# Layer 0 inverse square roots (degree factor and layer norm) moved to Ln and Exp on the Scalar engine

A Trainium2 kernel in raw Bass, reviewed for correctness before it was run.

## The reference

~~~python
import numpy as np
import jax
import jax.numpy as jnp
def _softmax(x, axis=-1):
    return jax.nn.softmax(x, axis=axis)
def _gelu(x):
    return jax.nn.gelu(x, approximate=True)
def _silu(x):
    return jax.nn.silu(x)
def _sigmoid(x):
    return jax.nn.sigmoid(x)
def _layernorm(x, axis=-1, eps=1e-05):
    m = jnp.mean(x, axis=axis, keepdims=True)
    v = jnp.var(x, axis=axis, keepdims=True)
    return (x - m) / jnp.sqrt(v + eps)
def _scatter_add(tgt, idx, src, axis=0):
    return tgt.at[idx].add(src)
def _segment_sum(src, seg, n):
    return jax.ops.segment_sum(src, seg, n)
kernel_name = 'mk_gnn_resnorm_d4_gnn_r32_118aaa'
def setup_inputs(seed: int=0):
    np.random.seed(seed)
    _w = jnp.asarray
    def _rec_inputs():
        import jax
        import jax.numpy as jnp
        _gk = jax.random.key(seed)
        x = -0.0001006 + 1 * jax.random.normal(jax.random.fold_in(_gk, 1), (50000, 96), jnp.float32)
        src = jax.random.randint(jax.random.fold_in(_gk, 2), (50000,), 0, 50000, jnp.int32)
        dst = jax.random.randint(jax.random.fold_in(_gk, 3), (50000,), 0, 50000, jnp.int32)
        _o = jnp.argsort(dst, stable=True)
        src = src[_o]
        dst = dst[_o]
        edge_attr_32 = 0.000196303 + 1.00016 * jax.random.normal(jax.random.fold_in(_gk, 12), (50000, 32), jnp.float32)
        return (x, src, dst, edge_attr_32)
    x, src, dst, edge_attr_32 = _rec_inputs()
    def _L0_gnn_setup():
        import jax, jax.numpy as jnp
        import numpy as np
        N_NODES = 50000
        N_EDGES = 25000
        D_FEAT = 96
        OUT_DIM = 96
        key = jax.random.key(seed)
        k1, k2, k3, k4 = jax.random.split(key, 4)
        x = jax.random.normal(k1, (N_NODES, D_FEAT), dtype=jnp.float32)
        W = jax.random.normal(k2, (D_FEAT, OUT_DIM), dtype=jnp.float32) / np.sqrt(D_FEAT)
        b = jnp.zeros((OUT_DIM,), dtype=jnp.float32)
        src = jax.random.randint(k3, (N_EDGES,), 0, N_NODES, dtype=jnp.int64)
        dst = jax.random.randint(k4, (N_EDGES,), 0, N_NODES, dtype=jnp.int64)
        return {'x': x, 'W': W, 'b': b, 'src': src, 'dst': dst}
    _L0_gnn_all = _L0_gnn_setup()
    _L0_gnn_in = {k: v for k, v in _L0_gnn_all.items() if k in ('W', 'b')}
    del _L0_gnn_all
    def _L1_gnn_setup():
        import jax, jax.numpy as jnp
        import numpy as np
        N, E = (50000, 25000)
        DIN = DOUT = 96
        DE = 32
        def _egnn_conv(x, src, dst, edge_attr, W_msg, W_edge, W_root, b):
            msg = x[src] @ W_msg + edge_attr @ W_edge
            agg = jax.ops.segment_max(msg, dst, num_segments=x.shape[0])
            agg = jnp.where(jnp.isneginf(agg), 0.0, agg)
            return agg + x @ W_root + b
        key = jax.random.key(seed)
        ks = jax.random.split(key, 10)
        rn = lambda k, sh, sc: jax.random.normal(k, sh, jnp.float32) * sc
        return {'X': rn(ks[0], (N, DIN), 1.0), 'edge_index': jax.random.randint(ks[1], (2, E), 0, N, jnp.int32), 'edge_attr': rn(ks[2], (E, DE), 1.0), 'W1_msg': rn(ks[3], (DIN, DOUT), DIN ** (-0.5)), 'W1_edge': rn(ks[4], (DE, DOUT), DE ** (-0.5)), 'W1_root': rn(ks[5], (DIN, DOUT), DIN ** (-0.5)), 'b1': jnp.zeros((DOUT,), jnp.float32), 'W2_msg': rn(ks[6], (DOUT, DOUT), DOUT ** (-0.5)), 'W2_edge': rn(ks[7], (DE, DOUT), DE ** (-0.5)), 'W2_root': rn(ks[8], (DOUT, DOUT), DOUT ** (-0.5)), 'b2': jnp.zeros((DOUT,), jnp.float32)}
    _L1_gnn_all = _L1_gnn_setup()
    _L1_gnn_in = {k: v for k, v in _L1_gnn_all.items() if k in ('W1_msg', 'W1_edge', 'W1_root', 'b1', 'W2_msg', 'W2_edge', 'W2_root', 'b2')}
    del _L1_gnn_all
    def _L2_gnn_setup():
        import jax, jax.numpy as jnp
        import numpy as np
        EPS = 1e-07
        BETA = 1.0
        key = jax.random.key(seed)
        k1, k2, k3, k4 = jax.random.split(key, 4)
        N, E, D_IN, D_OUT = (50000, 25000, 96, 96)
        feat = jax.random.normal(k1, (N, D_IN), dtype=jnp.float32)
        src = jax.random.randint(k2, (E,), 0, N, dtype=jnp.int32)
        dst = jax.random.randint(k3, (E,), 0, N, dtype=jnp.int32)
        W = jax.random.normal(k4, (D_IN, D_OUT), dtype=jnp.float32) / np.sqrt(D_IN)
        b = jnp.zeros((D_OUT,), dtype=jnp.float32)
        return {'feat': feat, 'src': src, 'dst': dst, 'W': W, 'b': b}
    _L2_gnn_all = _L2_gnn_setup()
    _L2_gnn_in = {k: v for k, v in _L2_gnn_all.items() if k in ('W', 'b')}
    del _L2_gnn_all
    def _L3_gnn_setup():
        import jax, jax.numpy as jnp
        import numpy as np
        N_NODES = 50000
        N_EDGES = 25000
        D_IN = 96
        D_OUT = 96
        NEG_SLOPE = 0.2
        key = jax.random.key(seed)
        k1, k2, k3, k4, k5 = jax.random.split(key, 5)
        x = jax.random.normal(k1, (N_NODES, D_IN), dtype=jnp.float32)
        W = jax.random.normal(k2, (D_IN, D_OUT), dtype=jnp.float32) * (1.0 / np.sqrt(D_IN))
        att_src = jax.random.normal(k3, (D_OUT,), dtype=jnp.float32) * 0.1
        att_dst = jax.random.normal(k4, (D_OUT,), dtype=jnp.float32) * 0.1
        bias = jnp.zeros((D_OUT,), dtype=jnp.float32)
        edge_index = jax.random.randint(k5, (2, N_EDGES), 0, N_NODES, dtype=jnp.int64)
        return {'x': x, 'W': W, 'att_src': att_src, 'att_dst': att_dst, 'bias': bias, 'edge_index': edge_index}
    _L3_gnn_all = _L3_gnn_setup()
    _L3_gnn_in = {k: v for k, v in _L3_gnn_all.items() if k in ('W', 'att_src', 'att_dst', 'bias')}
    del _L3_gnn_all
    return {'x': x, 'src': src, 'dst': dst, 'edge_attr_32': edge_attr_32, 'L0_gnn_W': _L0_gnn_in['W'], 'L0_gnn_b': _L0_gnn_in['b'], 'L1_gnn_W1_msg': _L1_gnn_in['W1_msg'], 'L1_gnn_W1_edge': _L1_gnn_in['W1_edge'], 'L1_gnn_W1_root': _L1_gnn_in['W1_root'], 'L1_gnn_b1': _L1_gnn_in['b1'], 'L1_gnn_W2_msg': _L1_gnn_in['W2_msg'], 'L1_gnn_W2_edge': _L1_gnn_in['W2_edge'], 'L1_gnn_W2_root': _L1_gnn_in['W2_root'], 'L1_gnn_b2': _L1_gnn_in['b2'], 'L2_gnn_W': _L2_gnn_in['W'], 'L2_gnn_b': _L2_gnn_in['b'], 'L3_gnn_W': _L3_gnn_in['W'], 'L3_gnn_att_src': _L3_gnn_in['att_src'], 'L3_gnn_att_dst': _L3_gnn_in['att_dst'], 'L3_gnn_bias': _L3_gnn_in['bias']}
def reference(x, src, dst, edge_attr_32, L0_gnn_W, L0_gnn_b, L1_gnn_W1_msg, L1_gnn_W1_edge, L1_gnn_W1_root, L1_gnn_b1, L1_gnn_W2_msg, L1_gnn_W2_edge, L1_gnn_W2_root, L1_gnn_b2, L2_gnn_W, L2_gnn_b, L3_gnn_W, L3_gnn_att_src, L3_gnn_att_dst, L3_gnn_bias):
    import jax
    import jax.numpy as jnp
    def _L0_gnn_ref(x, W, b, src, dst):
        import jax, jax.numpy as jnp
        import numpy as np
        N_NODES = 50000
        N_EDGES = 25000
        D_FEAT = 96
        OUT_DIM = 96
        ones = jnp.ones(src.shape[0], dtype=x.dtype)
        deg_out = jax.ops.segment_sum(ones, src, num_segments=N_NODES)
        deg_in = jax.ops.segment_sum(ones, dst, num_segments=N_NODES)
        inv_sqrt_out = jnp.where(deg_out > 0, jax.lax.rsqrt(deg_out), 0.0)
        inv_sqrt_in = jnp.where(deg_in > 0, jax.lax.rsqrt(deg_in), 0.0)
        h = x @ W
        coef = inv_sqrt_out[src] * inv_sqrt_in[dst]
        msg = h[src] * coef[:, None]
        agg = jax.ops.segment_sum(msg, dst, num_segments=N_NODES)
        return agg + b
    def _L1_gnn_ref(X, edge_index, edge_attr, W1_msg, W1_edge, W1_root, b1, W2_msg, W2_edge, W2_root, b2):
        import jax, jax.numpy as jnp
        import numpy as np
        N, E = (50000, 25000)
        DIN = DOUT = 96
        DE = 32
        def _egnn_conv(x, src, dst, edge_attr, W_msg, W_edge, W_root, b):
            msg = x[src] @ W_msg + edge_attr @ W_edge
            agg = jax.ops.segment_max(msg, dst, num_segments=x.shape[0])
            agg = jnp.where(jnp.isneginf(agg), 0.0, agg)
            return agg + x @ W_root + b
        src, dst = (edge_index[0], edge_index[1])
        c1 = jax.nn.leaky_relu(_egnn_conv(X, src, dst, edge_attr, W1_msg, W1_edge, W1_root, b1))
        c2 = jax.nn.leaky_relu(_egnn_conv(c1, src, dst, edge_attr, W2_msg, W2_edge, W2_root, b2))
        return c2
    def _L2_gnn_ref(feat, src, dst, W, b):
        import jax, jax.numpy as jnp
        import numpy as np
        EPS = 1e-07
        BETA = 1.0
        N = feat.shape[0]
        m = jax.nn.relu(feat[src]) + EPS
        logits = BETA * m
        seg_max = jax.ops.segment_max(logits, dst, num_segments=N)
        ex = jnp.exp(logits - seg_max[dst])
        denom = jax.ops.segment_sum(ex, dst, num_segments=N)
        a = ex / denom[dst]
        msg = jax.ops.segment_sum(a * m, dst, num_segments=N)
        feats = feat + msg
        return feats @ W + b
    def _L3_gnn_ref(x, W, att_src, att_dst, bias, edge_index):
        import jax, jax.numpy as jnp
        import numpy as np
        N_NODES = 50000
        N_EDGES = 25000
        D_IN = 96
        D_OUT = 96
        NEG_SLOPE = 0.2
        N = x.shape[0]
        h = x @ W
        loops = jnp.arange(N, dtype=edge_index.dtype)
        src = jnp.concatenate([edge_index[0], loops])
        dst = jnp.concatenate([edge_index[1], loops])
        a_src = h @ att_src
        a_dst = h @ att_dst
        e = jax.nn.leaky_relu(a_src[src] + a_dst[dst], NEG_SLOPE)
        m = jax.ops.segment_max(e, dst, num_segments=N)
        e = jnp.exp(e - m[dst])
        denom = jax.ops.segment_sum(e, dst, num_segments=N)
        alpha = e / (denom[dst] + 1e-16)
        out = jax.ops.segment_sum(h[src] * alpha[:, None], dst, num_segments=N)
        return jnp.tanh(out + bias)
    edge_index = jnp.stack([src, dst])
    x = _layernorm(x + _L0_gnn_ref(x, L0_gnn_W, L0_gnn_b, src, dst), axis=-1)
    x = _layernorm(x + _L1_gnn_ref(x, edge_index, edge_attr_32, L1_gnn_W1_msg, L1_gnn_W1_edge, L1_gnn_W1_root, L1_gnn_b1, L1_gnn_W2_msg, L1_gnn_W2_edge, L1_gnn_W2_root, L1_gnn_b2), axis=-1)
    x = _layernorm(x + _L2_gnn_ref(x, src, dst, L2_gnn_W, L2_gnn_b), axis=-1)
    x = _layernorm(x + _L3_gnn_ref(x, L3_gnn_W, L3_gnn_att_src, L3_gnn_att_dst, L3_gnn_bias, edge_index), axis=-1)
    return x
_drawn_inputs = setup_inputs
def setup_inputs(seed=0):
    import zlib
    import numpy as np
    out = dict(_drawn_inputs(seed))
    spreads = {'L0_gnn_b': (0.0, 0.1),
     'L1_gnn_b1': (0.0, 0.1),
     'L1_gnn_b2': (0.0, 0.1),
     'L2_gnn_b': (0.0, 0.1),
     'L3_gnn_bias': (0.0, 0.1)}
    factors = {}
    for name, (base, spread) in spreads.items():
        noise = np.random.default_rng([zlib.crc32(name.encode()), seed]).standard_normal(out[name].shape)
        drawn = base * np.exp(spread * noise) if base else spread * noise
        out[name] = jnp.asarray(drawn.astype(out[name].dtype))
    for name, factor in factors.items():
        out[name] = (out[name] * factor).astype(out[name].dtype)
    return out
~~~

## The kernel before

This version passed the check below.

Parts that the change does not touch are left out, as marked.

~~~python
import numpy as np
import concourse.bass as bass
from concourse import mybir
from contextlib import ExitStack
F32 = mybir.dt.float32
I32 = mybir.dt.int32
F16 = mybir.dt.float16
ALU = mybir.AluOpType
ACT = mybir.ActivationFunctionType
D = 96
DE = 32
Q = 8
N_NODES = 50000
N_EDGES = 50000
RAW = 8
LATE = 43
K = 391
KP = K + K % 2
NP = 128 * K
EP = NP
NCH = (K + Q - 1) // Q
FIX = K
TR = EP + 128
YW = D + 2
COUNT, ROW = D, D + 1
BITS = 9
BIG = 1.0e38
FAR = 1 << 20
WHOLE = 1.5 * (1 << 23)
LN_EPS = 1e-5
MSG_EPS = 1e-7
LEAK = 0.01
LEAK_ATT = 0.2
LATE_COL = (NCH - 1) * Q
# ... lines 35 to 37 left out
class Stage(ExitStack):
# ... lines 39 to 41 left out
    def sem(self, name):
        self.sems.append(self.enter_context(self.nc.semaphore(name)))
# ... lines 44 to 53 left out
STARTS = [b * Q for b in range(NCH - 1)] + [NCH * Q - 8, NCH * Q - 4, K, K + 1]
NL = len(STARTS) - 2
# ... lines 56 to 118 left out
def split(dve, v, hi, lo, t, ti):
# ... lines 120 to 129 left out
    return dve.scalar_tensor_tensor(lo, hi, float(-K), v, ALU.mult, ALU.add)
def norm_stats(dve, tile_of, n, st, mv, u, done):
    for q in range(n):
        dve.bn_stats(st[:, q, :], tile_of(q))
    dve.drain()
    for q in range(n):
        last = dve.bn_aggr(mv[:, u, q, :], st[:, q, :])
    last.then_inc(done, 1)
def norm_shift(dve, mv, rstd, shift, u, n, done):
    dve.scalar_tensor_tensor(shift[:, u, 0:n], mv[:, u, 0:n, 0], -1.0, rstd[:, u, 0:n],
                             ALU.mult, ALU.mult).then_inc(done, 1)
def norm_apply(act, tile_of, out_of, rstd, shift, u, n):
    for q in range(n):
        last = act.activation(out_of(q), tile_of(q), ACT.Identity, bias=shift[:, u, q:q + 1],
                              scale=rstd[:, u, q:q + 1])
    return last
def segment_kernel(nc, x, src_k, dst_ext, dst_before, starts, edge_k, W0, b0, W1m, W1e, W1r, b1, W2m, W2e, W2r, b2,
                   Wg, bg, Wa, att, ba, out):
    ctx = ExitStack()
    with ctx:
        def sb(name, shape, dt=F32):
            return ctx.enter_context(nc.sbuf_tensor(name, shape, dt))
        def sem(name):
            return ctx.enter_context(nc.semaphore(name))
        dram = lambda name, shape: nc.dram_tensor(name, shape, F32).ap()
# ... lines 155 to 173 left out
        k.pid_k = sb("pid_k", [128, 1])
        k.eps = sb("eps", [128, 1])
        k.msg_eps = sb("msg_eps", [128, 1])
        k.src = sb("src", [128, K], I32)
# ... lines 178 to 206 left out
def numbering(nc, k, stage, src_k, dst_ext, x, xraw):
    exact = lambda c: 4 if c % 5 == 1 else 3
    ctx = ExitStack()
    with ctx:
        def sb(name, shape, dt=F32):
            return ctx.enter_context(nc.sbuf_tensor("nu_" + name, shape, dt))
        def ps(name):
            return ctx.enter_context(nc.psum_tensor("nu_" + name, [128, 512], F32))
# ... lines 215 to 239 left out
        E = sb("E", [128, K])
        raw = sb("raw", [128, RAW, Q, D])
        psC, psU, psO = ps("psC"), ps("psU"), ps("psO")
        table = nc.dram_tensor("nu_table", (NP + K, 1), F32).ap()
# ... lines 244 to 312 left out
        def _(dve):
            dve.memset(k.eps[:, :], LN_EPS)
            dve.memset(k.msg_eps[:, :], MSG_EPS)
            dve.wait_ge(k.dst_in, 32)
# ... lines 317 to 392 left out
        def _(act):
            act.wait_ge(consts, 7)
            act.wait_ge(keyed, 1)
            for c in range(NCH):
                if c >= 2:
                    act.wait_ge(tallied, c - 1)
                for q in range(exact(c), tiles(c)):
                    made = act.activation(hot_lo[:, c % 2, q, :], k.iota_lo[:, :], ACT.Sign,
                                          bias=from_lo[:, c * Q + q:c * Q + q + 1])
                made.then_inc(upto_ready, 1)
        @block.tensor
# ... lines 404 to 419 left out
def entry(nc, k, stage, x, dst_before, starts, xs):
    RING = 8
    HOT = 4
    NHOT = (K + HOT - 1) // HOT
    YRING = 4
    HELD_BACK = 36
    TILES = RAW * Q
    GROUPS = TILES // HOT
    LOOKS = 3
    ctx = ExitStack()
    with ctx:
        def sb(name, shape, dt=F32):
            return ctx.enter_context(nc.sbuf_tensor("en_" + name, shape, dt))
        def ps(name, banks=1):
            return ctx.enter_context(nc.psum_tensor("en_" + name, [128, banks * 512], F32))
# ... lines 435 to 492 left out
        floored = sem("floored")
        rooted = sem("rooted")
        placed_rows = sem("placed_rows")
        x_in = [sem(f"x_in{u}") for u in range(YRING)]
# ... lines 497 to 540 left out
        def _(dve):
# ... lines 542 to 615 left out
            def look(n):
                i, tile = n // TILES, n % TILES
                dve.wait_ge(spread, n + 1)
                dve.scalar_tensor_tensor(picked[:, n % LOOKS, 0:K], k.iota_lo[:, 0:K], s_lo[:, tile:tile + 1], psL[n % 2][:, 0:K],
                                         ALU.is_equal, ALU.mult, accum_out=found[:, i, tile:tile + 1])\
                   .then_inc(looked, 1)
            dve.memset(y[:, :, :, COUNT:COUNT + 1], 1.0)
            dve.scalar_tensor_tensor(k.hrow[:, :], k.pid[:, :], float(LATE_COL), dcol[:, :], ALU.mult, ALU.add)
            dve.scalar_tensor_tensor(k.carry_from[:, :], ends[:, 0, :], k.dstf[:, K - 1:K], k.before[:, :],
# ... lines 625 to 642 left out
            write_table(0, s_hi[:, :])
            dve.wait_ge(rooted, 1)
            dve.reciprocal(factor, inv_out[:, :])
            dve.wait_ge(tallied, NHOT + 1)
            dve.reciprocal(t[:, 0:K], psB[:, 0:K])
            dve.drain()
            dve.tensor_tensor(t[:, 0:K], t[:, 0:K], psA[:, 0:K], ALU.mult)
# ... lines 650 to 668 left out
            dve.wait_ge(raw_rooted, 1)
            dve.reciprocal(k.raw_factor[:, :], found[:, 0, :])
            dve.tensor_copy(k.src[:, 0:TILES], found[:, 1, :])
        @block.scalar
        def _(act):
            act.wait_ge(keyed, 1)
            for c in range(NHOT + 1):
                u, n = c % 2, hots(c)
                if c < NHOT:
                    if c >= 2:
                        act.wait_ge(s_tallied, c - 1)
                    for q in range(n):
                        made = act.activation(hot_s_lo[:, u, q, :], k.iota_lo[:, :], ACT.Sign,
                                              bias=s_from[:, c * HOT + q:c * HOT + q + 1])
                    made.then_inc(s_signs, 1)
                act.wait_ge(hot, c + 1)
                act.activation(hot_hi_p[:, u, 0:n, :], hot_hi[:, u, 0:n, :], ACT.Copy,
                               scale=k.pid[:, :] if c < NHOT else 128.0).then_inc(weighted_p, 1)
                if c < GROUPS:
                    act.wait_ge(src_turned, c + 1)
                    act.activation(turned_hi[:, c * HOT * 128:(c + 1) * HOT * 128], psT[:, :], ACT.Copy)\
                       .then_inc(src_copied, 1)
            act.wait_ge(floored, 1)
            act.activation(inv_out[:, :], s_hi[:, :], ACT.Sqrt).then_inc(rooted, 1)
            act.wait_ge(placed_rows, 1)
            for c in range(NCH):
# ... lines 695 to 698 left out
                if c == TILES // LOOKS + 4:
                    act.wait_ge(looked, TILES)
                    act.activation(found[:, 0, :], found[:, 0, :], ACT.Sqrt).then_inc(raw_rooted, 1)
        @block.tensor
        def _(pe):
# ... lines 704 to 709 left out
                        if c == 0:
                            pe.wait_ge(ident_ready, 1)
                        else:
                            pe.wait_ge(src_copied, c)
                        for q in range(n):
                            turned = pe.matmul(psT[:, q * 128:(q + 1) * 128], hot_s_hi[:, u, q, :], ident_16[:, :],
                                               start=True, stop=True)
                        turned.then_inc(src_turned, 1)
                    pe.wait_ge(s_signs, c + 1)
                    for q in range(n):
                        done = pe.matmul(psS[:, 0:KP], hot_s_hi[:, u, q, :], hot_s_lo[:, u, q, :],
                                         start=c + q == 0, stop=c * HOT + q == K - 1)
                    done.then_inc(s_tallied, 1)
                pe.wait_ge(weighted_p, c + 1)
                pe.wait_ge(weighted_lo, c + 1)
                for q in range(n):
                    pe.matmul(psA[:, 0:KP], hot_hi_p[:, u, q, :], hot_lo[:, u, q, :], start=first and q == 0, stop=final)
                for q in range(n):
                    done = pe.matmul(psB[:, 0:KP], hot_hi[:, u, q, :], hot_lo[:, u, q, :],
                                     start=first and q == 0, stop=final)
                done.then_inc(tallied, 1)
            pe.wait_ge(src_copied, GROUPS)
            for i in range(2 * TILES):
                if i % TILES == 0:
                    pe.wait_ge(tabled, i // TILES + 1)
                if i >= 2:
                    pe.wait_ge(looked, i - 1)
                tile = i % TILES
                for part in range(2):
                    done = pe.matmul(psL[i % 2][:, 0:KP], turned_hi[:, tile * 128:(tile + 1) * 128],
                                     table[:, i // TILES, part, :], start=part == 0, stop=part == 1)
                done.then_inc(spread, 1)
def layer0(nc, k, stage, old, x, xraw, xs, hist, t1, r1, W0, b0, Wm, Wr, b):
    SLOTS = 4
    HALF = Q // 2
    ctx = ExitStack()
    with ctx:
        def sb(name, shape, dt=F32):
            return ctx.enter_context(nc.sbuf_tensor("l0_" + name, shape, dt))
        def ps(name, banks):
            return ctx.enter_context(nc.psum_tensor("l0_" + name, [128, banks * 512], F32))
        def sem(name):
            return stage.sem("l0_" + name)
        w0 = sb("w0", [D, D])
        b0r = sb("b0r", [128, D])
        no_head = sb("no_head", [128, 1])
        w = sb("w", [D + 1, 2 * D])
        G = sb("G", [128, SLOTS, Q, YW])
        F = sb("F", [128, 1, YW])
        inv = sb("inv", [128, 4, Q])
        st = sb("st", [128, Q, 6])
        mv = sb("mv", [128, 2, Q, 2])
        rstd = sb("rstd", [128, 2, Q])
        shift = sb("shift", [128, 2, Q])
        sT = sb("sT", [D, 2, Q * 128])
        xT = sb("xT", [D + 1, 2, Q * 128])
        tr_out = sb("tr_out", [128, 2, Q, 2 * D])
        psS, psX, psN, psP = ps("psS", 1), ps("psX", 1), ps("psN", 2), ps("psP", 4)
        N = psN[:, :].rearrange("p (q d) -> p q d", q=Q)
        P = psP[:, :].rearrange("p (b d) -> p b d", b=4)
        sums = psN[:, 512:512 + ROW]
        weights = sem("weights")
        gathered = Landed(k, "l0", SLOTS, RAW)
        raw_in = [sem(f"raw_in{s}") for s in range(SLOTS)]
        placed = [k.sem(f"l0_placed{c}") for c in range(LATE, NCH + 1)]
        kept = [sem(f"kept{s}") for s in range(SLOTS)]
        headed = k.sem("l0_headed")
        ready = sem("ready")
        chained = sem("chained")
        linked = sem("linked")
        carried = sem("carried")
        counted = sem("counted")
        turned_s = sem("turned_s")
        copied_s = sem("copied_s")
        mixed = sem("mixed")
        joined = sem("joined")
        measured = sem("measured")
        rooted = sem("rooted")
        factored = sem("factored")
        normed = sem("normed")
        turned_x = sem("turned_x")
        copied_x = sem("copied_x")
        multiplied = sem("multiplied")
        taken = sem("taken")
        stored = [sem(f"stored{u}") for u in range(2)]
        tile = lambda c: place(G, c) if c < NL else F[:, :, :]
        parts = lambda c: [range(a, min(a + HALF, width(c))) for a in range(0, width(c), HALF)]
        LAST = NL + 2
        block = ctx.enter_context(nc.Block())
        @block.sync
        def _(sp):
            clear(sp, old.sems)
            sp.dma_start(w0[:, :], W0).then_inc(weights, 16)
            sp.dma_start(w[0:D, 0:D], Wm).then_inc(weights, 16)
            sp.dma_start(w[0:D, D:2 * D], Wr).then_inc(weights, 16)
            sp.dma_start(w[D:D + 1, D:2 * D], b).then_inc(weights, 16)
            sp.dma_start(b0r[:, :], b0.to_broadcast([128, D])).then_inc(weights, 16)
            raw_rows = xraw.rearrange("(p c q) d -> p c q d", p=128, q=Q)
            def load_raw(c):
                s = c % SLOTS
                if c >= SLOTS:
                    sp.wait_ge(turned_s, fours(c - SLOTS + 1))
                    sp.wait_ge(counted, c - SLOTS + 1)
                    sp.wait_ge(chained, c - SLOTS + 2)
                    sp.wait_ge(kept[s], 16 * (c // SLOTS))
# ... lines 815 to 832 left out
        def _(pool):
# ... lines 834 to 839 left out
            for c in range(RAW, NL):
                s = c % SLOTS
                if SLOTS <= c < NCH:
                    pool.wait_ge(turned_s, fours(c - SLOTS + 1))
                    pool.wait_ge(counted, c - SLOTS + 1)
                    pool.wait_ge(chained, c - SLOTS + 2)
                    pool.wait_ge(kept[s], 16 * (c // SLOTS))
                for q in range(width(c)):
                    at = STARTS[c] + q
                    pool.indirect_dma_start(tile(c)[:, q, :], None, xs,
                                            bass.IndirectOffsetOnAxis(k.src[:, at:at + 1], 0))\
                        .then_inc(gathered.of(c), 16)
            for s in range(SLOTS):
                pool.wait_ge(kept[s], 16 * kept_before(s, SLOTS))
            pool.indirect_dma_start(F[:, 0, :], None, hist, bass.IndirectOffsetOnAxis(k.hrow[:, 0:1], 0))\
                .then_inc(headed, 16)
        @block.vector
        def _(dve):
            dve.memset(w[D:D + 1, 0:D], 0.0)
            dve.memset(xT[D:D + 1, :, :], 1.0).then_inc(ready, 1)
            make_pick(dve, k)
            dve.wait_ge(weights, 80)
            def chain(c):
                S = tile(c)
                if c < RAW:
                    dve.wait_ge(raw_in[c % SLOTS], 16 * (c // SLOTS + 1))
                    dve.memset(S[:, :, COUNT:YW], 1.0)
                    dve.tensor_tensor(S[:, :, 0:D], S[:, :, 0:D],
                                      k.raw_factor[:, span(c)].unsqueeze(2).to_broadcast([128, Q, D]), ALU.mult)
                else:
                    dve.wait_ge(gathered.of(c), gathered.by(c))
                    dve.tensor_copy(k.src[:, span(c)], S[:, :, ROW])
                dve.drain()
                for q in range(width(c)):
                    at = STARTS[c] + q
                    if at:
                        if q and at > 1:
                            dve.wait_ge(linked, links(c, q - 1))
                        before = S[:, q - 1, 0:ROW] if q else tile(c - 1)[:, width(c - 1) - 1, 0:ROW]
                        done = dve.scalar_tensor_tensor(S[:, q, 0:ROW], before, k.cont[:, at:at + 1],
                                                        S[:, q, 0:ROW], ALU.mult, ALU.add)
                        done.then_inc(linked if q < width(c) - 1 else chained, 1)
            def close():
                dve.wait_ge(headed, 16)
                dve.wait_ge(carried, 1)
                dve.scalar_tensor_tensor(F[:, 0, 0:ROW], F[:, 0, 0:ROW], k.head_early[:, 0:1], sums,
                                         ALU.mult, ALU.add).then_inc(chained, 1)
            def join(c):
                u, n, v = c % 2, width(c), inv[:, c % 4, 0:width(c)]
                block = STARTS[c] // Q if c < NL else NCH
                if c == NL or STARTS[c] % Q == 0:
                    if block < LATE:
                        early = k.early_placed
                        dve.wait_ge(early[block % len(early)], 128 * (block // len(early)) + 16 * tiles(block))
                    else:
                        dve.wait_ge(placed[block - LATE], 16 * tiles(block))
                    for q in range(0, tiles(block), 2):
                        a, n2 = cols(block).start + q, min(2, tiles(block) - q)
                        dve.tensor_tensor(k.O[:, a:a + n2, :], k.O[:, a:a + n2, :],
                                          b0r[:, :].unsqueeze(1).to_broadcast([128, n2, D]), ALU.add)
                dve.wait_ge(counted, c + 1)
                dve.reciprocal(v, v)
                dve.drain()
                if c < NL:
                    dve.tensor_tensor(v, v, k.lastok[:, span(c)], ALU.mult)
                    dve.drain()
                dve.wait_ge(mixed, c + 1)
                for q in range(n):
                    at = STARTS[c] + q
                    last = dve.scalar_tensor_tensor(k.O[:, at, :], N[:, q, 0:D], inv[:, c % 4, q:q + 1],
                                                    k.O[:, at, :], ALU.mult, ALU.add)
                last.then_inc(joined, 1)
                dve.drain()
                norm_stats(dve, lambda q: k.O[:, STARTS[c] + q, :], n, st, mv, u, measured)
            def factors(c):
                u, n = c % 2, width(c)
                dve.wait_ge(rooted, c + 1)
                dve.reciprocal(rstd[:, u, 0:n], rstd[:, u, 0:n])
                dve.drain()
                norm_shift(dve, mv, rstd, shift, u, n, factored)
            for t in range(LAST + 1):
                if t < NCH:
                    chain(t)
                if 1 <= t < NL + 2:
                    join(t - 1)
                    factors(t - 1)
                if t == NCH - 1:
                    for c in range(NCH, NL):
                        chain(c)
                if t == NCH:
                    close()
            dve.tensor_scalar(no_head[:, :], k.has_dead[:, :], -float(FAR), float(FAR), ALU.mult, ALU.add)
            dve.scalar_tensor_tensor(k.nidx[:, 0:K], k.dead[:, :], float(FAR), k.nidx[:, 0:K], ALU.mult, ALU.add)
            dve.drain()
            dve.tensor_tensor(k.nidx[:, FIX:FIX + 1], no_head[:, :], k.nidx[:, FIX:FIX + 1], ALU.add)
        @block.scalar
        def _(act):
            def count(c):
                act.wait_ge(chained, c + 1)
                if c >= 4:
                    act.wait_ge(joined, c - 3)
                act.activation(inv[:, c % 4, 0:width(c)], tile(c)[:, :, COUNT], ACT.Sqrt).then_inc(counted, 1)
            def root(c):
                u, n = c % 2, width(c)
                act.wait_ge(measured, c + 1)
                act.activation(rstd[:, u, 0:n], mv[:, u, 0:n, 1], ACT.Sqrt, bias=k.eps[:, :]).then_inc(rooted, 1)
            def apply(c):
                act.wait_ge(factored, c + 1)
                own = lambda q: k.O[:, STARTS[c] + q, :]
                norm_apply(act, own, own, rstd, shift, c % 2, width(c)).then_inc(normed, 1)
            def copy(c, i, psum, to, turned, multiplied, copied):
                part = parts(c)[i]
                lanes = slice(part[0] * 128, (part[-1] + 1) * 128)
                act.wait_ge(turned, fours(c) + i + 1)
                if c >= 2:
                    act.wait_ge(multiplied, c - 1)
                act.activation(to[0:D, c % 2, lanes], psum[0:D, 0:len(part) * 128], ACT.Copy).then_inc(copied, 1)
            def take(c):
                u = c % 2
                act.wait_ge(multiplied, c + 1)
                if c >= 2:
                    act.wait_ge(stored[u], 32 * (c // 2))
                if width(c) > 1:
                    to = tr_out[:, u, :, :].rearrange("p (b q) d -> p b (q d)", b=4)
                    for a in range(0, (width(c) + 1) // 2, 2):
                        z = min(a + 2, (width(c) + 1) // 2)
                        last = act.activation(to[:, a:z, :], P[:, a:z, 0:4 * D], ACT.Copy)
                    last.then_inc(taken, 1)
                else:
                    act.activation(tr_out[:, u, 0, :], P[:, 0, 0:2 * D], ACT.Copy).then_inc(taken, 1)
            act.wait_ge(ready, 1)
            for t in range(LAST + 1):
                for i in range(2):
                    if t >= 2 and i < len(parts(t - 2)):
                        copy(t - 2, i, psX, xT, turned_x, multiplied, copied_x)
                    if t < NL + 1 and i < len(parts(t)):
                        copy(t, i, psS, sT, turned_s, mixed, copied_s)
                if t < NL + 1:
                    count(t)
                if 1 <= t < NL + 2:
                    root(t - 1)
                    apply(t - 1)
                if t >= 2:
                    take(t - 2)
        @block.tensor
        def _(pe):
            pe.wait_ge(ready, 1)
            pe.wait_ge(weights, 80)
            def turn_half(c, i, psum, tile_of, copied, turned):
                part = parts(c)[i]
                if c + i:
                    pe.wait_ge(copied, fours(c) + i)
                turn(pe, psum, lambda q: tile_of(part[q]), len(part), k.ident).then_inc(turned, 1)
            def turn_s(c, i):
                pe.wait_ge(chained, c + 1)
                turn_half(c, i, psS, lambda q: tile(c)[:, q, 0:D], copied_s, turned_s)
            def turn_x(c, i):
                pe.wait_ge(normed, c + 1)
                turn_half(c, i, psX, lambda q: k.O[:, STARTS[c] + q, :], copied_x, turned_x)
            def mix(c):
                pe.wait_ge(copied_s, fours(c + 1))
                if c >= 1:
                    pe.wait_ge(joined, c)
                for q in range(width(c)):
                    last = pe.matmul(N[:, q, 0:D], sT[:, c % 2, q * 128:(q + 1) * 128], w0[:, :], start=True, stop=True)
                last.then_inc(mixed, 1)
            def multiply(c):
                pe.wait_ge(copied_x, fours(c + 1))
                if c >= 1:
                    pe.wait_ge(taken, c)
                for q in range(width(c)):
                    last = pe.matmul(P[:, q // 2, q % 2 * 2 * D:(q % 2 + 1) * 2 * D],
                                     xT[:, c % 2, q * 128:(q + 1) * 128], w[:, :], start=True, stop=True)
                last.then_inc(multiplied, 1)
            for t in range(LAST + 1):
                if t == NCH:
                    pe.wait_ge(chained, NL)
                    pe.matmul(sums, k.carry_from[:, :], tile(NL - 1)[:, width(NL - 1) - 1, 0:ROW],
                              start=True, stop=False)
                    pick_head(pe, k, sums, tile, ROW, True).then_inc(carried, 1)
                for i in range(2):
                    if t >= 2 and i < len(parts(t - 2)):
                        turn_x(t - 2, i)
# ... lines 1023 to 1028 left out
def layer1(nc, k, stage, old, name, table, root_rows, hist, edge_k, We, to, node):
    first = name == "a"
    SLOTS = 4
    HELD = 3
    PACK = Q // 2
    ctx = ExitStack()
    with ctx:
        def sb(tag, shape, dt=F32):
            return ctx.enter_context(nc.sbuf_tensor(f"l1{name}_{tag}", shape, dt))
        def ps(tag, banks):
            return ctx.enter_context(nc.psum_tensor(f"l1{name}_{tag}", [128, banks * 512], F32))
# ... lines 1040 to 1042 left out
        G = sb("G", [128, SLOTS, Q, D])
        F = sb("F", [128, 1, D])
        R = sb("R", [128, HELD, Q, D])
# ... lines 1046 to 1048 left out
        if first:
# ... lines 1050 to 1054 left out
            P = psP[:, :].rearrange("p (q d) -> p q d", q=Q)
            leaked = psT[:, :].rearrange("p (q d) -> p q d", q=Q)[:, :, 0:D]
        else:
            st = sb("st", [128, Q, 6])
            mv = sb("mv", [128, 2, Q, 2])
            lg = sb("lg", [128, 2, Q])
            rstd = sb("rstd", [128, 2, Q])
            shift = sb("shift", [128, 2, Q])
            m, leaked = (ps(tag, 2)[:, :].rearrange("p (q d) -> p q d", q=Q)[:, :, 0:D] for tag in ("psM", "psL"))
            t_out = sb("t_out", [128, 2, Q, 2 * D])
        WAYS = 1 if first else 2
        psE = [ps(f"psE{u}", 2) for u in range(WAYS)]
        E = [half[:, :].rearrange("p (q d) -> p q d", q=Q) for half in psE]
# ... lines 1068 to 1089 left out
        else:
            measured, rooted, factored, normed = sem("measured"), sem("rooted"), sem("factored"), sem("normed")
            relued, exped, weighted = sem("relued"), sem("exped"), sem("weighted")
        tile = lambda c: place(G, c) if c < NL else F[:, :, :]
        V = lambda c: E[STARTS[c] // Q % WAYS][:, STARTS[c] % Q:STARTS[c] % Q + width(c), 0:D]
        LAST = NL + 1
# ... lines 1096 to 1158 left out
        def _(dve):
# ... lines 1160 to 1164 left out
            def chain(c):
                S = tile(c)
# ... lines 1167 to 1201 left out
            def join(c):
# ... lines 1203 to 1220 left out
                else:
# ... lines 1222 to 1224 left out
                    dve.drain()
                    norm_stats(dve, lambda q: k.O[:, STARTS[c] + q, :], n, st, mv, c % 2, measured)
            def factors(c):
                dve.wait_ge(rooted, c + 1)
                norm_shift(dve, mv, rstd, shift, c % 2, width(c), factored)
            def weigh(c):
                u, n = c % 2, width(c)
# ... lines 1232 to 1254 left out
        def _(act):
            if not first:
                act.preload_act_table_set("natural_log_exp_and_others")
            act.wait_ge(ready, 1)
            def copy(c):
# ... lines 1260 to 1270 left out
            def root(c):
                u, n = c % 2, width(c)
                act.wait_ge(measured, c + 1)
                act.activation(lg[:, u, 0:n], mv[:, u, 0:n, 1], ACT.Ln, bias=k.eps[:, :])
                act.drain()
                act.activation(rstd[:, u, 0:n], lg[:, u, 0:n], ACT.Exp, scale=-0.5).then_inc(rooted, 1)
            def apply(c):
                u, n = c % 2, width(c)
                act.wait_ge(factored, c + 1)
                own = lambda q: k.O[:, STARTS[c] + q, :]
                norm_apply(act, own, own, rstd, shift, u, n).then_inc(normed, 1)
                act.drain()
                if c >= 1:
# ... lines 1284 to 1286 left out
                if c >= 2:
                    act.wait_ge(stored[u], 16 * (c // 2))
                act.activation(t_out[:, u, 0:n, 0:D], m[:, 0:n, :], ACT.Exp, bias=k.msg_eps[:, :]).then_inc(exped, 1)
            for t in range(LAST + 1):
                if first:
# ... lines 1292 to 1347 left out
def layer2(nc, k, stage, old, table, hist, t4, Wg, bg, Wa, att, ba):
    SLOTS = 3
    W2 = 2 * D
    ctx = ExitStack()
    with ctx:
        def sb(name, shape, dt=F32):
            return ctx.enter_context(nc.sbuf_tensor("l2_" + name, shape, dt))
        def ps(name, banks):
            return ctx.enter_context(nc.psum_tensor("l2_" + name, [128, banks * 512], F32))
# ... lines 1357 to 1362 left out
        G = sb("G", [128, SLOTS, Q, W2])
        F = sb("F", [128, 1, W2])
        inv = sb("inv", [128, 2, Q, D])
        vT = sb("vT", [D + 1, Q * 128])
        xT = sb("xT", [D + 1, Q * 128])
        st = sb("st", [128, Q, 6])
        mv = sb("mv", [128, 2, Q, 2])
        lg = sb("lg", [128, 2, Q])
        rstd = sb("rstd", [128, 2, Q])
        shift = sb("shift", [128, 2, Q])
        t_out = sb("t_out", [128, 2, Q, D + 2])
        psT, psX, psN, psP = ps("psT", 2), ps("psX", 2), ps("psN", 2), ps("psP", 2)
        N = psN[:, :].rearrange("p (q d) -> p q d", q=Q)
        W4 = D + 2
        PACK = 5
# ... lines 1378 to 1399 left out
        measured = sem("measured")
        rooted = sem("rooted")
        factored = sem("factored")
        normed = sem("normed")
# ... lines 1404 to 1410 left out
        LATE = 0
        LAST = NL + LATE + 5
# ... lines 1413 to 1450 left out
        def _(dve):
# ... lines 1452 to 1458 left out
            def chain(c):
                S = tile(c)
# ... lines 1461 to 1480 left out
            def join(c):
                u, n = c % 2, width(c)
                dve.drain()
                if c < NL:
                    for q in range(n):
                        at = STARTS[c] + q
                        last = dve.scalar_tensor_tensor(inv[:, u, q, :], shares[:, q, :], k.lastok[:, at:at + 1],
                                                        k.O[:, at, :], ALU.mult, ALU.add)
                else:
                    last = dve.tensor_tensor(inv[:, u, 0:n, :], shares[:, 0:n, :], k.O[:, span(c), :], ALU.add)
                last.then_inc(joined, 1)
            def add(c):
# ... lines 1493 to 1495 left out
            def measure(c):
                u, n = c % 2, width(c)
                dve.drain()
                norm_stats(dve, lambda q: k.O[:, STARTS[c] + q, :], n, st, mv, u, measured)
            def factors(c):
                dve.wait_ge(rooted, c + 1)
                norm_shift(dve, mv, rstd, shift, c % 2, width(c), factored)
            def take_own(c):
                dve.wait_ge(taken, c + 1)
# ... lines 1505 to 1523 left out
        def _(act):
            def invert(c):
                v = shares[:, 0:width(c), :]
                act.wait_ge(chained, c + 1)
                if c >= 1:
                    act.wait_ge(copied_v, c)
                act.activation(v, tile(c)[:, :, 0:D], ACT.Ln)
                act.drain()
                act.activation(v, v, ACT.Exp, scale=-1.0).then_inc(inverted, 1)
            def copy_v(c):
                act.wait_ge(turned_v, c + 1)
# ... lines 1535 to 1537 left out
            def root(c):
                u, n = c % 2, width(c)
                act.wait_ge(measured, c + 1)
                act.activation(lg[:, u, 0:n], mv[:, u, 0:n, 1], ACT.Ln, bias=k.eps[:, :])
                act.drain()
                act.activation(rstd[:, u, 0:n], lg[:, u, 0:n], ACT.Exp, scale=-0.5).then_inc(rooted, 1)
            def apply(c):
                act.wait_ge(factored, c + 1)
                own = lambda q: k.O[:, STARTS[c] + q, :]
                norm_apply(act, own, own, rstd, shift, c % 2, width(c)).then_inc(normed, 1)
            def copy_x(c):
                act.wait_ge(turned_x, c + 1)
# ... lines 1550 to 1552 left out
            def take(c):
# ... lines 1554 to 1560 left out
                last.then_inc(taken, 1)
            act.preload_act_table_set("natural_log_exp_and_others")
            act.wait_ge(ready, 2)
            for t in range(LAST + 1):
# ... lines 1565 to 1577 left out
        def _(pe):
# ... lines 1579 to 1584 left out
            def turn_v(c):
                pe.wait_ge(joined, c + 1)
                if c >= 1:
                    pe.wait_ge(copied_v, c)
                turn(pe, psT, lambda q: inv[:, c % 2, q, :], width(c), k.ident).then_inc(turned_v, 1)
            def mix(c):
                pe.wait_ge(copied_v, c + 1)
# ... lines 1592 to 1623 left out
def layer3(nc, k, stage, t4, hist, out):
    SLOTS = 4
    W3 = D + 1
    SCORE, TOP = D, D + 1
    ctx = ExitStack()
    with ctx:
        def sb(name, shape, dt=F32):
            return ctx.enter_context(nc.sbuf_tensor("l3_" + name, shape, dt))
        def ps(name):
            return ctx.enter_context(nc.psum_tensor("l3_" + name, [128, 512], F32))
        def sem(name):
            return stage.sem("l3_" + name)
        G = sb("G", [128, SLOTS, Q, YW])
        F = sb("F", [128, 1, YW])
        H = sb("H", [128, 2, Q, YW])
# ... lines 1639 to 1652 left out
        X = sb("X", [128, 128])
        XT = sb("XT", [128, 128])
        fixed_top = sb("fixed_top", [128, 4])
        e_out = sb("e_out", [128, 3, Q, D])
        st = sb("st", [128, Q, 6])
        mv = sb("mv", [128, 2, Q, 2])
        rstd = sb("rstd", [128, 2, Q])
        shift = sb("shift", [128, 2, Q])
        psR, psX, psF, psK = ps("psR"), ps("psX"), ps("psF"), ps("psK")
        ex = psK[:, 0:2 * 4 * Q].rearrange("p (u i q) -> p u i q", u=2, i=4)
        share = psK[:, 2 * 4 * Q:2 * 6 * Q].rearrange("p (u i q) -> p u i q", u=2, i=2)
        psY = ctx.enter_context(nc.psum_tensor("l3_psY", [128, 1024], F32))
        psB = ctx.enter_context(nc.psum_tensor("l3_psB", [128, 1024], F32))
# ... lines 1666 to 1688 left out
        measured = sem("measured")
        rooted = sem("rooted")
        factored = sem("factored")
        normed = sem("normed")
        scattered = [k.sem(f"l3_scattered{u}") for u in range(2)]
        tile = lambda c: place(G, c) if c < NL else F[:, :, :]
        LAST = NL + 1
# ... lines 1696 to 1743 left out
        def _(dve):
# ... lines 1745 to 1760 left out
            def score(c):
                u, at, n = c % 2, STARTS[c], width(c)
                S = tile(c)
# ... lines 1764 to 1832 left out
            def weigh(c):
# ... lines 1834 to 1839 left out
                dve.drain()
                dve.reciprocal(total[:, 0:n], total[:, 0:n])
                dve.drain()
                dve.tensor_tensor(share[:, u, :, 0:n], ex[:, u, 2:4, 0:n],
# ... lines 1844 to 1857 left out
            def measure(c):
# ... lines 1859 to 1862 left out
                dve.drain()
                norm_stats(dve, lambda q: e_out[:, c % 3, q, :], n, st, mv, u, measured)
            def factors(c):
                u, n = c % 2, width(c)
                dve.wait_ge(rooted, c + 1)
                dve.reciprocal(rstd[:, u, 0:n], rstd[:, u, 0:n])
                dve.drain()
                norm_shift(dve, mv, rstd, shift, u, n, factored)
            for t in range(LAST + 1):
                if t < NL:
# ... lines 1873 to 1885 left out
        def _(act):
            def exps(c):
                u, n = c % 2, width(c)
                act.wait_ge(scored, c + 1)
                if c >= 2:
                    act.wait_ge(weighed, c - 1)
                act.activation(ex[:, u, :, 0:n], dd[:, u, :, 0:n], ACT.Exp).then_inc(exped, 1)
            def close():
                u = NL % 2
                act.wait_ge(maxed, 1)
                act.activation(X[:, :], X[:, :], ACT.Exp, bias=fixed_top[:, 2:3]).then_inc(weighted, 1)
                act.activation(diag[:, 0:1], fixed_top[:, 3:4], ACT.Exp)
                act.wait_ge(scored, NL + 1)
                act.wait_ge(weighed, NL - 1)
                act.activation(ex[:, u, 2:4, 0:1], dd[:, u, 2:4, 0:1], ACT.Exp).then_inc(exped, 1)
            def tanh(c):
                u, n = c % 2, width(c)
# ... lines 1903 to 1906 left out
            def root(c):
                u, n = c % 2, width(c)
                act.wait_ge(measured, c + 1)
                act.activation(rstd[:, u, 0:n], mv[:, u, 0:n, 1], ACT.Sqrt, bias=k.eps[:, :]).then_inc(rooted, 1)
            def apply(c):
                u, n = c % 2, width(c)
                act.wait_ge(factored, c + 1)
                norm_apply(act, lambda q: e_out[:, c % 3, q, :], lambda q: k.O[:, STARTS[c] + q, :], rstd, shift, u, n)\
                    .then_inc(normed, 1)
            for t in range(LAST + 1):
# ... lines 1917 to 1937 left out
def kernel(**inputs):
# ... lines 1939 to 1942 left out
    def put(name, array):
        arrays[name] = np.ascontiguousarray(array)
        return nc.dram_tensor(name, arrays[name].shape, mybir.dt.from_np(arrays[name].dtype),
# ... lines 1946 to 1965 left out
    out = nc.dram_tensor("out", (NP, D), F32, kind="ExternalOutput").ap()
# ... lines 1967 to 1970 left out
~~~

## The change

Layer 0 needs 1/sqrt(count) for each segment and 1/sqrt(var + eps) for each layer-norm row. The old version took a Scalar `Sqrt` and finished with a Vector `reciprocal` and a drain. The new version computes both as `Exp(-0.5 * Ln(x))` on the Scalar engine through a small scratch `lg`, with the table set `natural_log_exp_and_others` loaded up front. This takes two Vector reciprocals and two drains off each trip of `join` and `factors`, as layers 1 and 2 already do.

~~~diff
--- before.py
+++ after.py
@@ -758,8 +758,9 @@
         F = sb("F", [128, 1, YW])
         inv = sb("inv", [128, 4, Q])
         st = sb("st", [128, Q, 6])
         mv = sb("mv", [128, 2, Q, 2])
+        lg = sb("lg", [128, Q])
         rstd = sb("rstd", [128, 2, Q])
         shift = sb("shift", [128, 2, Q])
         sT = sb("sT", [D, 2, Q * 128])
         xT = sb("xT", [D + 1, 2, Q * 128])
@@ -897,10 +898,8 @@
                         a, n2 = cols(block).start + q, min(2, tiles(block) - q)
                         dve.tensor_tensor(k.O[:, a:a + n2, :], k.O[:, a:a + n2, :],
                                           b0r[:, :].unsqueeze(1).to_broadcast([128, n2, D]), ALU.add)
                 dve.wait_ge(counted, c + 1)
-                dve.reciprocal(v, v)
-                dve.drain()
                 if c < NL:
                     dve.tensor_tensor(v, v, k.lastok[:, span(c)], ALU.mult)
                     dve.drain()
                 dve.wait_ge(mixed, c + 1)
@@ -913,10 +912,8 @@
                 norm_stats(dve, lambda q: k.O[:, STARTS[c] + q, :], n, st, mv, u, measured)
             def factors(c):
                 u, n = c % 2, width(c)
                 dve.wait_ge(rooted, c + 1)
-                dve.reciprocal(rstd[:, u, 0:n], rstd[:, u, 0:n])
-                dve.drain()
                 norm_shift(dve, mv, rstd, shift, u, n, factored)
             for t in range(LAST + 1):
                 if t < NCH:
                     chain(t)
@@ -937,13 +934,17 @@
             def count(c):
                 act.wait_ge(chained, c + 1)
                 if c >= 4:
                     act.wait_ge(joined, c - 3)
-                act.activation(inv[:, c % 4, 0:width(c)], tile(c)[:, :, COUNT], ACT.Sqrt).then_inc(counted, 1)
+                act.activation(lg[:, 0:width(c)], tile(c)[:, :, COUNT], ACT.Ln)
+                act.drain()
+                act.activation(inv[:, c % 4, 0:width(c)], lg[:, 0:width(c)], ACT.Exp, scale=-0.5).then_inc(counted, 1)
             def root(c):
                 u, n = c % 2, width(c)
                 act.wait_ge(measured, c + 1)
-                act.activation(rstd[:, u, 0:n], mv[:, u, 0:n, 1], ACT.Sqrt, bias=k.eps[:, :]).then_inc(rooted, 1)
+                act.activation(lg[:, 0:n], mv[:, u, 0:n, 1], ACT.Ln, bias=k.eps[:, :])
+                act.drain()
+                act.activation(rstd[:, u, 0:n], lg[:, 0:n], ACT.Exp, scale=-0.5).then_inc(rooted, 1)
             def apply(c):
                 act.wait_ge(factored, c + 1)
                 own = lambda q: k.O[:, STARTS[c] + q, :]
                 norm_apply(act, own, own, rstd, shift, c % 2, width(c)).then_inc(normed, 1)
@@ -966,8 +967,9 @@
                         last = act.activation(to[:, a:z, :], P[:, a:z, 0:4 * D], ACT.Copy)
                     last.then_inc(taken, 1)
                 else:
                     act.activation(tr_out[:, u, 0, :], P[:, 0, 0:2 * D], ACT.Copy).then_inc(taken, 1)
+            act.preload_act_table_set("natural_log_exp_and_others")
             act.wait_ge(ready, 1)
             for t in range(LAST + 1):
                 for i in range(2):
                     if t >= 2 and i < len(parts(t - 2)):
~~~

## The check

The check is the build for the chip, then a run in the instruction-level simulator with its race detector on. The run must end, and the outputs must be finite and agree with the reference within bounds. The ways it can end:

A. it passes
B. a data race: two accesses to the same memory (SBUF, PSUM or DRAM) that nothing orders, a PSUM bank conflict among them
C. a semaphore race: a wait that different increments can meet, or an increment or clear that is not ordered with a wait and can change what the wait sees
D. deadlock or hang: instructions wait on each other for ever, whether the build finds the cycle, the simulator stops, or the run times out
E. NaN or inf turns up in an output or on the way
F. wrong values: finite, but they differ from the reference by more than the check allows
G. a read of memory that was never written or still holds another tile's data, or an access out of bounds
H. the build refuses the kernel: no space, an operand or instruction that the hardware rules do not allow, or a check of the builder such as low-precision accumulation
I. the chip stops the program with an error

## The review, before the run

**Vector order in `join`, after the removed drain.** This is the riskiest place. The removed pair was `dve.reciprocal(v, v)` and `dve.drain()`. That drain covered more than `v`, because `join` may first write `k.O` with `dve.tensor_tensor(k.O[:, a:a + n2, :], ..., b0r..., ALU.add)`. It later reads `k.O[:, at, :]` in the `scalar_tensor_tensor`.

- For `c < NL`, the branch `dve.tensor_tensor(v, v, k.lastok...)` with its own `dve.drain()` still stands between the two. This case is safe.
- For `c == NL`, that branch is skipped. With K = 391 and Q = 8, NCH is 49. `STARTS` ends 384, 388, 391, 392, so NL is 50 and chunk 50 is the single column 391 (`FIX`).
- The guard `if c == NL or STARTS[c] % Q == 0` holds there with `block = NCH`, so the bias add runs on the fix-up column. `cols` and `tiles` are not shown, but `placed` has an entry for block NCH, and the column that needs `b0` is 391.
- What follows is `wait_ge(counted, 51)`, then `wait_ge(mixed, 51)`, then the read of `k.O[:, 391, :]`. No drain is left.

**Whether those waits order the pair.** `counted` 51 comes from ACT after `chained` 51, which `close()` raises at t = 49. `mixed` 51 comes from PE after `copied_s` and `joined` 50. The bias add of `join(50)` runs at t = 51 and increments nothing. Both waits can therefore already be satisfied, and neither shows that the add has landed.

It is a read after write on one engine with nothing between. The Trainium skill's VectorE page says such a pair needs a semaphore or an intervening operation. This kernel follows that rule elsewhere, with the `linked` waits in `chain` and the drain before `norm_stats`.

**`lg`, one buffer for `count` and `root`.** Each use is Ln, `act.drain()`, Exp, so the read after write is covered.

- The Ln of `count(t+1)` follows the Exp of `root(t-1)`, because `apply` waits `factored`, which waits `rooted`.
- The Ln of `root(t-1)` follows the Exp read of `count(t)` with no drain. `measured` t implies only `counted` t, which is `count(t-1)`.
- This is a write after read on one in-order engine. It is less dangerous than the first place, but it also lacks an explicit order.

**`factors` without its drain.** `norm_shift` reads `mv` written by `bn_aggr`. `measured` goes to ACT and `rooted` comes back, so the waits order it. Layers 1 and 2 use this exact form.

**`inv` ring of 4.** `count(c)` waits `joined >= c - 3` before it overwrites slot c % 4. The Exp carries `counted`, so DVE sees the finished value.

**G slots.** `counted` now fires after Ln, drain and Exp, so a slot's COUNT column is still read before the slot is reloaded.

**Semaphore counts.** `counted`, `rooted`, `measured` and `factored` each still get one increment per chunk, 51 in all. No wait lost its producer, so no deadlock appears.

**Numerics.** Counts of at least 1 give a finite Ln. A zero count would give infinity in both versions. Variance has eps as its bias. Exp and Ln share one set, and the accuracy is what layers 1 and 2 already rely on.

**Space and operands.** `lg` adds 32 bytes per partition. `k.O` takes about 147 KiB and the layer 0 tiles about 43 KiB, which is tight beside the kept index arrays but probably fits. `preload_act_table_set` and `act.drain()` are used the same way elsewhere.

Least trust: `join(NL)`, the bias add on `k.O[:, 391]` followed by the undrained accumulate.

A 11%, B 81%, C 1%, D 1%, E 1%, F 2%, G 1%, H 2%, I 0%.

Forecast: B.

## The result

The version failed with a data race.

~~~text
RaceCondition: Single-core race (core 0)
WRITE(l0_lg) without proper synchronization with prior op READ(l0_lg) which is Activation instruction #799, but this WRITE is only synchronized with Activation instructions through #798.
Prior Instruction I-11295 : ACT Activation out=[dt.float32@l0_inv_set+8:[[32, 128], [1, 8]]] in=[dt.float32@l0_lg_set:[[8, 128], [1, 8]], 0, -0.5, 0] func=ActivationFunctionType.Exp  update:S[l0_counted]++1
Current Instruction I-11297 : ACT Activation wait:S[l0_measured]>=1 out=[dt.float32@l0_lg_set:[[8, 128], [1, 8]]] in=[dt.float32@l0_mv_set+1:[[32, 128], [2, 8]], dt.float32@eps_set:[[1, 128], [1, 1]], 1, 0] func=ActivationFunctionType.Ln 
~~~

## The repair

A later version passed the same check. Against the failing version:

~~~diff
--- before.py
+++ after.py
@@ -753,19 +753,19 @@
         w0 = sb("w0", [D, D])
         b0r = sb("b0r", [128, D])
         no_head = sb("no_head", [128, 1])
         w = sb("w", [D + 1, 2 * D])
         G = sb("G", [128, SLOTS, Q, YW])
         F = sb("F", [128, 1, YW])
         inv = sb("inv", [128, 4, Q])
         st = sb("st", [128, Q, 6])
         mv = sb("mv", [128, 2, Q, 2])
-        lg = sb("lg", [128, Q])
+        lg = sb("lg", [128, 4, Q])
         rstd = sb("rstd", [128, 2, Q])
         shift = sb("shift", [128, 2, Q])
         sT = sb("sT", [D, 2, Q * 128])
         xT = sb("xT", [D + 1, 2, Q * 128])
         tr_out = sb("tr_out", [128, 2, Q, 2 * D])
         psS, psX, psN, psP = ps("psS", 1), ps("psX", 1), ps("psN", 2), ps("psP", 4)
         N = psN[:, :].rearrange("p (q d) -> p q d", q=Q)
         P = psP[:, :].rearrange("p (b d) -> p b d", b=4)
         sums = psN[:, 512:512 + ROW]
@@ -895,19 +895,19 @@
                     else:
                         dve.wait_ge(placed[block - LATE], 16 * tiles(block))
                     for q in range(0, tiles(block), 2):
                         a, n2 = cols(block).start + q, min(2, tiles(block) - q)
                         dve.tensor_tensor(k.O[:, a:a + n2, :], k.O[:, a:a + n2, :],
                                           b0r[:, :].unsqueeze(1).to_broadcast([128, n2, D]), ALU.add)
                 dve.wait_ge(counted, c + 1)
                 if c < NL:
                     dve.tensor_tensor(v, v, k.lastok[:, span(c)], ALU.mult)
-                    dve.drain()
+                dve.drain()
                 dve.wait_ge(mixed, c + 1)
                 for q in range(n):
                     at = STARTS[c] + q
                     last = dve.scalar_tensor_tensor(k.O[:, at, :], N[:, q, 0:D], inv[:, c % 4, q:q + 1],
                                                     k.O[:, at, :], ALU.mult, ALU.add)
                 last.then_inc(joined, 1)
                 dve.drain()
                 norm_stats(dve, lambda q: k.O[:, STARTS[c] + q, :], n, st, mv, u, measured)
             def factors(c):
@@ -929,27 +929,27 @@
             dve.scalar_tensor_tensor(k.nidx[:, 0:K], k.dead[:, :], float(FAR), k.nidx[:, 0:K], ALU.mult, ALU.add)
             dve.drain()
             dve.tensor_tensor(k.nidx[:, FIX:FIX + 1], no_head[:, :], k.nidx[:, FIX:FIX + 1], ALU.add)
         @block.scalar
         def _(act):
             def count(c):
                 act.wait_ge(chained, c + 1)
                 if c >= 4:
                     act.wait_ge(joined, c - 3)
-                act.activation(lg[:, 0:width(c)], tile(c)[:, :, COUNT], ACT.Ln)
+                act.activation(lg[:, c % 2, 0:width(c)], tile(c)[:, :, COUNT], ACT.Ln)
                 act.drain()
-                act.activation(inv[:, c % 4, 0:width(c)], lg[:, 0:width(c)], ACT.Exp, scale=-0.5).then_inc(counted, 1)
+                act.activation(inv[:, c % 4, 0:width(c)], lg[:, c % 2, 0:width(c)], ACT.Exp, scale=-0.5).then_inc(counted, 1)
             def root(c):
                 u, n = c % 2, width(c)
                 act.wait_ge(measured, c + 1)
-                act.activation(lg[:, 0:n], mv[:, u, 0:n, 1], ACT.Ln, bias=k.eps[:, :])
+                act.activation(lg[:, 2 + u, 0:n], mv[:, u, 0:n, 1], ACT.Ln, bias=k.eps[:, :])
                 act.drain()
-                act.activation(rstd[:, u, 0:n], lg[:, 0:n], ACT.Exp, scale=-0.5).then_inc(rooted, 1)
+                act.activation(rstd[:, u, 0:n], lg[:, 2 + u, 0:n], ACT.Exp, scale=-0.5).then_inc(rooted, 1)
             def apply(c):
                 act.wait_ge(factored, c + 1)
                 own = lambda q: k.O[:, STARTS[c] + q, :]
                 norm_apply(act, own, own, rstd, shift, c % 2, width(c)).then_inc(normed, 1)
             def copy(c, i, psum, to, turned, multiplied, copied):
                 part = parts(c)[i]
                 lanes = slice(part[0] * 128, (part[-1] + 1) * 128)
                 act.wait_ge(turned, fours(c) + i + 1)
                 if c >= 2:
~~~

## Which parts matter

Each of these was run through the same check:

- only the part of the repair at lines 762 to 762 (from `lg = sb("lg", [128, Q])`) of the failing version: was refused by the build ("IndexError: slice (Some(0), Some(8), None) for dimension 1 is out of range [0, 4] for [128, 4, 8] /   line 197, in segment_kernel: layer0(nc, k, second, first, x, xraw, xs, h0, t1, r1, W0, b0, W1m, W1r, b1) /   line 932, in layer0: @block.scalar")
- only the part of the repair at lines 938 to 940 (from `act.activation(lg[:, 0:width(c)], tile(c)[:, :, COUNT], ACT.Ln)`) of the failing version: was refused by the build ("IndexError: too many indices for AP: access pattern is 2-dimensional, but 3 were indexed /   line 197, in segment_kernel: layer0(nc, k, second, first, x, xraw, xs, h0, t1, r1, W0, b0, W1m, W1r, b1) /   line 932, in layer0: @block.scalar")
- only the part of the repair at lines 944 to 946 (from `act.activation(lg[:, 0:n], mv[:, u, 0:n, 1], ACT.Ln, bias=k.eps[:, :])`) of the failing version: was refused by the build ("IndexError: too many indices for AP: access pattern is 2-dimensional, but 3 were indexed /   line 197, in segment_kernel: layer0(nc, k, second, first, x, xraw, xs, h0, t1, r1, W0, b0, W1m, W1r, b1) /   line 932, in layer0: @block.scalar")
- the repair without its part at lines 762 to 762 (from `lg = sb("lg", [128, Q])`) of the failing version: was refused by the build ("IndexError: too many indices for AP: access pattern is 2-dimensional, but 3 were indexed /   line 197, in segment_kernel: layer0(nc, k, second, first, x, xraw, xs, h0, t1, r1, W0, b0, W1m, W1r, b1) /   line 932, in layer0: @block.scalar")
- the repair without its part at lines 904 to 904 (from `dve.drain()`) of the failing version: failed with a data race ("RaceCondition: Single-core race (core 0) / READ(O) without proper synchronization with prior op WRITE(O) which is DVE instruction #3040, but this READ is only synchronized with DVE instructions through #3038. / Prior Instruction I-11262 : DVE TensorTensor wait:S[l0_placed49]>=16 out=[dt.float32@O_set+37536:[[37632, 128], [1, 96]]] in=[dt.float32@O_set+37536:[[37632, 128], [1, 96]], dt.float32@l0_b0r_set:[[96, 128], [1, 96]]] op=AluOpType.add ")
- the repair without its part at lines 938 to 940 (from `act.activation(lg[:, 0:width(c)], tile(c)[:, :, COUNT], ACT.Ln)`) of the failing version: was refused by the build ("IndexError: slice (Some(0), Some(8), None) for dimension 1 is out of range [0, 4] for [128, 4, 8] /   line 197, in segment_kernel: layer0(nc, k, second, first, x, xraw, xs, h0, t1, r1, W0, b0, W1m, W1r, b1) /   line 932, in layer0: @block.scalar")

## Why

**The fault.** The change gives `count` and `root` one scratch, `lg = sb("lg", [128, Q])`. Each writes it with Ln and reads it back with Exp. `act.drain()` stands between that Ln and that Exp, but no wait or drain orders the Exp of `count` before the Ln of the `root` that follows.

At trip t the Scalar engine runs `count(t)` and then `root(t-1)`. The message can be counted onto a trip:

- The current instruction waits `S[l0_measured]>=1`. `root(c)` waits `measured, c + 1`, so this is `root(0)`, at t = 1.
- The prior Exp writes `l0_inv_set+8`. A slot of `inv` is 8 wide, so this is slot 1, and at t = 1 that is `count(1)`.

The Exp of `count(1)` reads all 8 columns of `lg`, and the Ln of `root(0)` overwrites them. The only wait between them is `measured` 1. The Vector engine raises it in `join(0)`, which waits `counted` 1, so it proves `count(0)` finished. The Exp of `count(1)` raises `counted` 2, which nothing on that path waits for. "Only synchronized ... through #798" against a read at #799 fits this: the drain inside `count(1)` covers its Ln, and the Exp after it is not covered.

The other reuses of the single `lg` have an order. `root(t-1)` to `count(t+1)` passes through `apply(t-1)`, which waits `factored`, which follows `rooted`. `count(0)` to `count(1)` passes through the copies. The second copy at t = 1 waits for a turn that itself waits on the first copy, and the first copy comes after the Exp of `count(0)`. That chain uses `fours`, which is left out above; its meaning is inferred from the waits.

The old version had no such scratch: `count` wrote only `inv` and `root` only `rstd`.

**A second fault lies behind it.** The removed `dve.reciprocal(v, v)` / `dve.drain()` pair also ordered the bias add into `k.O` before the accumulate. For `c < NL` the drain after the `lastok` multiply does the same work. For `c == NL` that branch is skipped.

The repair without its `dve.drain()` line fails with READ(O) against WRITE(O). The address is `O_set+37536` = 391 × 96, the fix-up column, and the wait is `l0_placed49`, block NCH.

**The repair.**

- Four rows of `lg`: `count` uses rows 0 and 1, `root` uses rows 2 and 3. The Exp of `count` and the Ln of `root` no longer touch the same bytes. Reuse of a row comes two calls later, with at least one `act.drain()` between. This cures the overlap; it does not hide it.
- `dve.drain()` moved out of `if c < NL:`. This orders the bias add before the accumulate in `join(NL)`. The run shows it is needed. It has nothing to do with the `lg` message.

**Not settled.** Every trial that split the `lg` edits was refused by the build on indexing, so the runs do not separate those lines. By the code, the split between `count` and `root` does the work and the parity rows are margin; not run. An `act.drain()` before the Ln of `root` should order the single `lg` as well, still with the Vector drain; not run. The failing version with only the Vector drain added is not run.

## On a chip

No harm is shown for the `lg` race: it is a write after a read on one engine, the Trainium skill's PSUM page calls the Scalar queue strict FIFO, and no page reports this order going wrong. The missing Vector drain is the kind that can do harm, because the VectorE page measured stale reads between two consecutive Vector operations. Its test with a tensor input read the tail of the earlier write, while this reader starts at the first of 96 columns, so wrong values in the fix-up column are possible but not shown.

## The review in hindsight

The forecast B was right, and the review names both races. The deciding step for the tool's message is "The Ln of `root(t-1)` follows the Exp read of `count(t)` with no drain. `measured` t implies only `counted` t, which is `count(t-1)`". At t = 1 that is exactly the reported pair.

Its main suspect was also real. The run without the Vector drain fails on `k.O` column 391 in `join(NL)`, as the review worked out.

The ranking is weak as a guide to what the check reports, though as a judgement of harm on a chip it agrees with the section above. It called the `lg` overlap "a write after read on one in-order engine" and "less dangerous", and gave "Least trust" to `join(NL)`. In these runs the checker did not take engine order alone as order on the Scalar or Vector engine, and on the Scalar engine that held for a write after a read. The `lg` pair also comes at trip 1 and the `k.O` pair at trip 51, so the simulated run reaches `lg` first. Placing both on the trip counter would have shown this before any run.

It also did not check the `count(0)` to `count(1)` reuse of `lg`, which in the code shown only the copy handshake orders.

## What to carry to other kernels

When one operation becomes two through a scratch buffer, check every later write of that scratch against the last read of the previous user, not only the read after its own write. A drain between write and read does not cover the read that follows it, and the race check did not accept the Scalar or Vector engine's own order as synchronization here. When a drain is removed together with the operation it followed, list every earlier write it also ordered, and try each branch that skips the remaining drain.
